# A change to a kernel

A Trainium2 kernel in raw Bass. Each change is traced through the code before it is run; then its result is given, and at the end why.

## The inputs

From the reference program:

~~~python
kernel_name = 'mk_rec_standalone_d1_rec_r8_9c95ec'
~~~

The reference program's inputs, by name, type and shape:

~~~text
r_keys: float32 [2048, 200, 64]
r_queries: float32 [2048, 1, 64]
r_mask: int32 [2048, 200]
L0_rec_W1: float32 [256, 80]
L0_rec_b1: float32 [80]
L0_rec_alpha1: float32 [80]
L0_rec_g1: float32 [80]
L0_rec_be1: float32 [80]
L0_rec_W2: float32 [80, 40]
L0_rec_b2: float32 [40]
L0_rec_alpha2: float32 [40]
L0_rec_g2: float32 [40]
L0_rec_be2: float32 [40]
L0_rec_W3: float32 [40, 1]
L0_rec_b3: float32 [1]
L0_rec_alpha3: float32 [1]
L0_rec_g3: float32 [1]
L0_rec_be3: float32 [1]
~~~

## The kernel

This version passes the check below. Parts that the changes do not touch are left out, as marked.

~~~python
from contextlib import ExitStack
import concourse.bass as bass
from concourse import mybir
F32 = mybir.dt.float32
I32 = mybir.dt.int32
ALU = mybir.AluOpType
ACT = mybir.ActivationFunctionType
P = 128
BATCHES, TOKENS, E = 2048, 200, 64
H1, H2 = 80, 40
EPS = 1e-8
TINY = 2.0 ** -40
BANK = 512
GROUPS = BATCHES // 8
COLS = 4 * TOKENS
RING = 4
BLOCKS = GROUPS // RING
RING_X = 8
BLOCKS_X = GROUPS // RING_X
MAIN = 64
REST = H1 - MAIN
MCOLS = 2 * H1
TILES_C = GROUPS // 2
FULL = 16
FULLS = TILES_C // FULL
RING_C = 4
UNITS = BATCHES // 32
RING_D = 4
POOL_B = 400
POOL_C = 240
CUT_B = 2 * COLS - POOL_B
CUT_C = 2 * COLS - POOL_C
X3_HALF = FULLS * TOKENS
CHUNKS = (96, 104)
CH = max(CHUNKS)
K_ID = 0
K_GA = K_ID + P
K_GB = K_GA + P
K_SA = K_GB + P
K_SB = K_SA + H1
K_G2 = K_SB + H1
K_S2 = K_G2 + P
K_G3 = K_S2 + 2 * H2
K_COLS = K_G3 + P
(Q_B1A, Q_B1B, Q_G1, Q_BE1, Q_AL1, Q_B2, Q_G2, Q_BE2, Q_AL2, Q_W3A, Q_W3B, Q_B3, Q_G3, Q_BE3,
 Q_AL3, Q_W2) = range(16)
Q_COLS = Q_W2 + H2
def mask_dice_attention(nc, keysT, keysU, queriesT, mask, w1, params, consts, x1_main, x1_rest, x2_dram, out):
    with ExitStack() as ctx:
        def sb(name, shape, dt=F32):
            return ctx.enter_context(nc.sbuf_tensor(name, shape, dt))
        def sem(name):
            return ctx.enter_context(nc.semaphore(name))
        def sems(name, n):
            return [sem(f"{name}{r}") for r in range(n)]
        psum = ctx.enter_context(nc.psum_tensor("psum", [P, 8, BANK], F32))
        con = sb("con", [P, K_COLS])
        par = sb("par", [P, Q_COLS])
        w1s = sb("w1s", [P, 4, H1])
        wA = sb("wA", [P, H1])
        wArest = sb("wArest", [P, 2 * REST])
        wB = sb("wB", [P, MCOLS])
        wD = sb("wD", [P, MCOLS])
        tmp = sb("tmp", [P, 16])
        w2d = sb("w2d", [P, 64])
        w3z = sb("w3z", [P, 62])
        sc1 = sb("sc1", [P, 4])
        sc2 = sb("sc2", [P, 4])
        sc3 = sb("sc3", [P, 4])
        n_ad = max(RING * (COLS + 4 * MCOLS + COLS) + 2 * 2 * TOKENS + 2 * (GROUPS * 4) + GROUPS,
                   RING_D * 2 * 4 * BANK + 2 * (BATCHES + 32) + RING_D * 2 * 64 + 2 * RING_D * BANK)
        n_bc = max(RING * (2 * COLS + COLS) + 12 * GROUPS,
                   2 * RING_C * 2 * COLS + 3 * FULLS * 2 * TOKENS)
        arena_ad = sb("arena_ad", [P, n_ad])
        arena_bc = sb("arena_bc", [P, n_bc])
        def cutter(arena):
            at = [0]
            def cut(n):
                at[0] += n
                return arena[:, at[0] - n:at[0]]
            return cut
        cut = cutter(arena_ad)
        keysA = cut(RING * COLS).rearrange("p (r n) -> p r n", r=RING)
        wM = cut(RING * 4 * MCOLS).rearrange("p (r j m) -> p r j m", r=RING, j=4)
        xMain = cut(RING * COLS).rearrange("p (r n) -> p r n", r=RING)
        xRest = cut(2 * 2 * TOKENS).rearrange("p (r n) -> p r n", r=2)
        qT = cut(GROUPS * 4)
        cMain = cut(GROUPS * 4)
        cRest = cut(GROUPS)
        cut = cutter(arena_ad)
        keysD = cut(RING_D * 2 * 4 * BANK).rearrange("p (r c t n) -> p r c t n", r=RING_D, c=2, t=4)
        sT = cut(2 * (BATCHES + 32)).rearrange("p (c n) -> p c n", c=2)
        sU = cut(RING_D * 2 * 64).rearrange("p (r c n) -> p r c n", r=RING_D, c=2)
        oD = cut(2 * RING_D * BANK).rearrange("p (s u n) -> p s u n", s=2, u=RING_D)
        x1 = cutter(arena_ad)(RING_X * 2 * COLS).rearrange("p (r n) -> p r n", r=RING_X)
        cut = cutter(arena_bc)
        h1 = cut(RING * 2 * COLS).rearrange("p (r n) -> p r n", r=RING)
        x2 = cut(RING * COLS).rearrange("p (r n) -> p r n", r=RING)
        stMain = cut(6 * 2 * GROUPS)
        stRest = cut(6 * GROUPS // 2)
        cut(2 * RING_C * COLS + 3 * FULLS * 2 * TOKENS - 3 * RING * COLS - 15 * GROUPS)
        st2 = cut(12 * GROUPS)
        cut = cutter(arena_bc)
        x2c = cut(RING_C * 2 * COLS).rearrange("p (r g n) -> p r g n", r=RING_C, g=2)
        x3 = cut(FULLS * 2 * TOKENS)
        s3 = cut(FULLS * 2 * TOKENS)
        maskF = cut(FULLS * 2 * TOKENS)
        maskI = s3.bitcast(I32)
        p2 = cut(RING_C * 2 * COLS).rearrange("p (r n) -> p r n", r=RING_C)
        st3 = sb("st3", [P, 6 * FULLS])
        const_loaded = sem("const_loaded")
        keysA_loaded = sems("keysA_loaded", RING)
        x1main_stored = sems("x1main_stored", RING)
        x1rest_stored = sems("x1rest_stored", 2)
        x1_loaded = sems("x1_loaded", RING_X)
        x2_stored = sems("x2_stored", RING)
        x2c_loaded = sems("x2c_loaded", RING_C)
        mask_loaded = sem("mask_loaded")
        keysD_loaded = sems("keysD_loaded", RING_D)
        out_stored = sems("out_stored", 2)
        small = sem("small")
        setup_done = sem("setup_done")
        c_ready = sem("c_ready")
        wM_built = sems("wM_built", RING)
        wM_scaled = sems("wM_scaled", RING)
        x1_done = sems("x1_done", RING)
        main_out = sems("main_out", 2)
        rest_out = sems("rest_out", 2)
        st_main_done = sems("st_main_done", RING)
        st_rest_done = sems("st_rest_done", 2)
        stat_in = sem("stat_in")
        stat_sum = sem("stat_sum")
        root_in = sem("root_in")
        root_out = sem("root_out")
        dice_ready = sem("dice_ready")
        p1_ready = sems("p1_ready", RING)
        h1_ready = sems("h1_ready", RING_X)
        y1_ready = sems("y1_ready", RING_X)
        pool_b = sem("pool_b")
        x2_done = sems("x2_done", RING)
        x2_out = sems("x2_out", RING)
        st2_done = sems("st2_done", RING)
        p2_ready = sems("p2_ready", RING_C)
        h2_ready = sems("h2_ready", RING_C)
        y2_ready = sems("y2_ready", RING_C)
        pool_c = sem("pool_c")
        mask_ready = sem("mask_ready")
        xm_ready = sem("xm_ready")
        x3_done = sems("x3_done", RING_C)
        x3_out = sem("x3_out")
        p3_ready = sem("p3_ready")
        s_ready = sem("s_ready")
        sT_done = sem("sT_done")
        sT_out = sems("sT_out", 2)
        sU_ready = sems("sU_ready", RING_D)
        o_done = sems("o_done", RING_D)
        o_out = sems("o_out", RING_D)
        def wait_reuse(eng, s, n):
            if not (isinstance(n, int) and n == 0):
                eng.wait_ge(s, n)
        block = ctx.enter_context(nc.Block())
        @block.sync
        def _(sp):
            sp.dma_start(con[:, :], consts).then_inc(const_loaded, 16)
            sp.dma_start(par[:, :], params).then_inc(const_loaded, 16)
            w1_v = w1.rearrange("(i e) c -> e i c", i=4)
            for h in range(2):
                sp.dma_start(w1s[64 * h:64 * h + 64, :, :], w1_v).then_inc(const_loaded, 16)
            sp.dma_start(qT, queriesT).then_inc(const_loaded, 16)
            def load_keys(i, r):
                sp.dma_start(keysA[:, r, :], keysT[bass.ds(RING * i + r, 1), :, :]
                             .rearrange("a p n -> (a p) n")).then_inc(keysA_loaded[r], 16)
            def store_x1(i, r):
                sp.wait_ge(main_out[r % 2], 2 * i + (r // 2 + 1))
                sp.dma_start(x1_main[bass.ds(RING * i + r, 1), :, :].rearrange("a p n -> (a p) n"),
                             xMain[:, r, :]).then_inc(x1main_stored[r], 16)
                if r % 2:
                    b = r // 2
                    sp.wait_ge(rest_out[b], i + 1)
                    sp.dma_start(x1_rest[bass.ds(2 * i + b, 1), :, :].rearrange("a p n -> (a p) n"),
                                 xRest[:, b, :]).then_inc(x1rest_stored[b], 16)
# ... lines 182 to 198 left out
            def load_x1(i, r):
                sp.dma_start(x1[0:MAIN, r, :].rearrange("c (h n) -> c h n", h=2),
                             x1_main[bass.ds(RING_X * i + r, 1), :, :]
                             .rearrange("a (h c) n -> (a c) h n", h=2)).then_inc(x1_loaded[r], 16)
                g = r % 2
                rest = x1_rest[bass.ds(RING_X // 2 * i + r // 2, 1), :, g * TOKENS:(g + 1) * TOKENS]
                for h in range(2):
                    sp.dma_start(x1[MAIN:H1, r, h * COLS:(h + 1) * COLS].rearrange("c (j t) -> c j t", j=4),
                                 rest.rearrange("a (j h c) t -> h (a c) j t", j=4, h=2)[h]
                                 ).then_inc(x1_loaded[r], 16)
            def store_x2(i, r):
                sp.wait_ge(x2_out[r % RING], 2 * i + (r // RING + 1))
                for h in range(2):
                    sp.dma_start(x2_dram[bass.ds(RING_X * i + r, 1), h * H2:(h + 1) * H2, :]
                                 .rearrange("a c n -> (a c) n"),
                                 x2[64 * h:64 * h + H2, r % RING, :]).then_inc(x2_stored[r % RING], 16)
            def blocks_b(i, first):
                for r in range(RING_X):
                    sp.wait_ge(h1_ready[r], i)
                    sp.wait_ge(y1_ready[r], i)
                    load_x1(i, r)
                    if r >= 2:
                        store_x2(i - 1, r - 2)
                    elif not first:
                        store_x2(i - 2, r + RING_X - 2)
            for r in range(RING_X):
                load_x1(0, r)
            blocks_b(1, True)
            with sp.Fori(2, BLOCKS_X) as i:
                blocks_b(i, False)
            for r in (RING_X - 2, RING_X - 1):
                store_x2(BLOCKS_X - 2, r)
            for r in range(RING_X):
                store_x2(BLOCKS_X - 1, r)
            for r in range(RING):
                sp.wait_ge(x2_stored[r], 32 * BLOCKS)
                sp.wait_ge(st2_done[r], BLOCKS)
            sp.dma_start(maskI, mask).then_inc(mask_loaded, 16)
            def load_x2(F, t):
                sp.dma_start(x2c[0:2 * H2, t % RING_C, :, :],
                             x2_dram[bass.ds(2 * (FULL * F + t), 2), :, :].rearrange("g c n -> c g n")
                             ).then_inc(x2c_loaded[t % RING_C], 16)
            def load_unit(i, r):
                for c, n in enumerate(CHUNKS):
                    sp.dma_start(keysD[0:n, r, c, :, :],
                                 keysU[bass.ds(RING_D * i + r, 1), c * CHUNKS[0]:c * CHUNKS[0] + n, :, :]
                                 .rearrange("a p t n -> (a p) t n")).then_inc(keysD_loaded[r], 16)
            for t in range(RING_C):
                load_x2(0, t)
            for r in range(RING_D):
                load_unit(0, r)
            for t in range(RING_C, FULL):
                sp.wait_ge(x3_done[t % RING_C], t // RING_C)
                load_x2(0, t)
            with sp.Fori(1, FULLS) as F:
                for t in range(FULL):
                    sp.wait_ge(x3_done[t % RING_C], (FULL // RING_C) * F + t // RING_C)
                    load_x2(F, t)
            def store_out(i, s):
                for b in range(8):
                    sp.dma_start(out[bass.ds(RING_D * i, RING_D), :, b, :].rearrange("u t e -> t u e"),
                                 oD[b:b + 97:32, s, :, E * b:E * b + E]).then_inc(out_stored[s], 16)
            def blocks_d(i, s):
                for r in range(RING_D):
                    sp.wait_ge(o_done[r], i)
                    load_unit(i, r)
                for r in range(RING_D):
                    sp.wait_ge(o_out[r], i)
                store_out(i - 1, s)
# ... lines 268 to 278 left out
        def _(pool):
            pool.wait_ge(setup_done, 1)
            def add_wB(i, r):
                pool.wait_ge(wM_scaled[r], i + 1)
                pool.tensor_tensor(wM[:, r, :, :], wM[:, r, :, :],
                                   wB[:, :].unsqueeze(1).broadcast_to([P, 4, MCOLS]),
                                   ALU.add).then_inc(wM_built[r], 1)
            with pool.Fori(0, BLOCKS) as i:
                for r in range(RING):
                    add_wB(i, r)
            beta1 = sc1[0:H1, 2:3].broadcast_to([H1, POOL_B])
            def gate1_pool(i, r):
                pool.wait_ge(p1_ready[r % RING], 2 * i + (r // RING + 1))
                y = h1[0:H1, r % RING, CUT_B:]
                pool.tensor_tensor(y, y, beta1, ALU.add).then_inc(pool_b, 1)
                pool.wait_ge(pool_b, RING_X * i + (r + 1))
                pool.tensor_tensor(y, y, x1[0:H1, r, CUT_B:], ALU.mult).then_inc(y1_ready[r], 1)
            with pool.Fori(0, BLOCKS_X) as i:
                for r in range(RING_X):
                    gate1_pool(i, r)
            beta2 = sc2[0:2 * H2, 2:3].broadcast_to([2 * H2, POOL_C])
            pool.wait_ge(mask_loaded, 16)
            pool.tensor_scalar(maskF, maskI, -1.0, 1.0, ALU.mult, ALU.add).then_inc(mask_ready, 1)
            with pool.Fori(0, FULLS) as F:
                for t in range(FULL):
                    q = t % RING_C
                    pool.wait_ge(p2_ready[q], (FULL // RING_C) * F + (t // RING_C + 1))
                    y = p2[0:2 * H2, q, CUT_C:]
                    pool.tensor_tensor(y, y, beta2, ALU.add).then_inc(pool_c, 1)
                    pool.wait_ge(pool_c, FULL * F + (t + 1))
                    pool.tensor_tensor(y, y, x2c[0:2 * H2, q, 1, CUT_C - COLS:], ALU.mult
                                       ).then_inc(y2_ready[q], 1)
            pool.wait_ge(x3_out, FULLS)
            pool.wait_ge(mask_ready, 1)
            for n in range(2):
                pool.tensor_tensor(maskF[:, n * X3_HALF:(n + 1) * X3_HALF], maskF[:, n * X3_HALF:(n + 1) * X3_HALF],
                                   x3[:, n * X3_HALF:(n + 1) * X3_HALF], ALU.mult).then_inc(xm_ready, 1)
        @block.tensor
        def _(pe):
            pe.wait_ge(setup_done, 1)
            half = GROUPS * 2
            for n in range(2):
                for h in range(2):
# ... lines 322 to 325 left out
            for j in range(4):
                last = pe.matmul(psum[32 * j:32 * j + 32, 2, 0:GROUPS], wArest[:, :], qj[:, j, :],
                                 start=True, stop=True)
            last.then_inc(c_ready, 1)
            pe.wait_ge(small, SMALL_C)
            def x1_group(i, r):
                s, b = r % 2, r // 2
# ... lines 333 to 341 left out
                for j in range(4):
                    last = pe.matmul(psum[32 * j:32 * j + 32, 4 + b, s * TOKENS:(s + 1) * TOKENS],
                                     wM[:, r, j, 2 * MAIN:MCOLS], keysA[:, r, j * TOKENS:(j + 1) * TOKENS],
                                     start=True, stop=True)
                last.then_inc(x1_done[r], 1)
            for r in range(RING):
                x1_group(0, r)
# ... lines 349 to 351 left out
            def averages(step, outs):
                pe.wait_ge(stat_in, step)
                for col, terms in outs:
                    for n, (k, m, v) in enumerate(terms):
                        last = pe.matmul(psum[0:m, 6, col:col + 1], con[:, k:k + m], tmp[:, v:v + 1],
                                         start=(n == 0), stop=(n == len(terms) - 1))
                last.then_inc(stat_sum, 1)
            def warm_up():
                for _ in range(4):
                    pe.matmul(psum[:, 7, :], con[:, 0:P], con[:, 0:BANK], start=True, stop=True)
            averages(1, [(0, [(K_GA, P, 0)]), (3, [(K_GB, P, 2)])])
            averages(2, [(1, [(K_SA, H1, 0), (K_SB, H1, 2)]), (2, [(K_SA, H1, 4), (K_SB, H1, 6)])])
            warm_up()
            pe.wait_ge(dice_ready, 1)
            def x2_group(i, r):
                q = r % RING
                wait_reuse(pe, x2_out[q], 2 * i + r // RING)
                pe.wait_ge(h1_ready[r], i + 1)
                for a in range(2):
                    for h in range(2):
                        c = h * COLS + a * (COLS // 2)
                        if c + COLS // 2 > CUT_B:
                            pe.wait_ge(y1_ready[r], i + 1)
                        last = pe.matmul(psum[64 * h:64 * h + 64, 2 * q + a, 0:COLS // 2], w2d[0:H1, :],
                                         h1[0:H1, q, c:c + COLS // 2], start=True, stop=True)
                last.then_inc(x2_done[q], 1)
            for r in range(RING_X):
                x2_group(0, r)
            with pe.Fori(1, BLOCKS_X) as i:
                for r in range(RING_X):
                    x2_group(i, r)
            averages(3, [(0, [(K_G2, P, 0)])])
            averages(4, [(1, [(K_S2, 2 * H2, 0)]), (2, [(K_S2, 2 * H2, 4)])])
            warm_up()
            pe.wait_ge(dice_ready, 2)
            def x3_full(F):
                wait_reuse(pe, x3_out, F)
                for t in range(FULL):
                    q = t % RING_C
                    pe.wait_ge(h2_ready[q], (FULL // RING_C) * F + (t // RING_C + 1))
                    for g in range(2):
                        for a in range(2):
                            ct = 2 * g + a
                            c = g * COLS + a * 2 * TOKENS
                            if ct == 3:
                                pe.wait_ge(y2_ready[q], (FULL // RING_C) * F + (t // RING_C + 1))
                            last = pe.matmul(psum[32 * ct:32 * ct + 32, 0, 0:2 * TOKENS],
                                             w3z[0:2 * H2, 30 - 2 * t:62 - 2 * t],
                                             p2[0:2 * H2, q, c:c + 2 * TOKENS],
                                             start=(t == 0), stop=(t == FULL - 1))
                    last.then_inc(x3_done[q], 1)
            x3_full(0)
            with pe.Fori(1, FULLS) as F:
                x3_full(F)
            averages(5, [(0, [(K_G3, P, 0)])])
            averages(6, [(1, [(K_G3, P, 4)])])
            for n in range(FULLS):
                pe.wait_ge(s_ready, n + 1)
                if n >= 2:
                    pe.wait_ge(sT_out[0], n)
                    pe.wait_ge(sT_out[1], n - 1)
                for par_ in range(2):
                    c0 = (2 * n + par_) * TOKENS
                    for c, m in enumerate(CHUNKS):
                        last = pe.transpose(psum[0:m, c + 2 * (n % 2), par_ * P:(par_ + 1) * P],
                                            s3[:, c0:c0 + m], con[:, K_ID:K_ID + P])
                        c0 += m
                last.then_inc(sT_done, 1)
            def unit_sums(i, r):
                pe.wait_ge(keysD_loaded[r], 32 * i + 32)
                wait_reuse(pe, o_out[r], i)
                pe.wait_ge(sU_ready[r], i + 1)
                for c, n in enumerate(CHUNKS):
                    for t in range(4):
                        last = pe.matmul(psum[32 * t:32 * t + 32, 4 + r, :], sU[0:n, r, c, 8 * t:8 * t + 32],
                                         keysD[0:n, r, c, t, :], start=(c == 0), stop=(c == 1))
                last.then_inc(o_done[r], 1)
            for r in range(RING_D):
                unit_sums(0, r)
# ... lines 431 to 434 left out
        def _(act):
            def root(n):
                act.wait_ge(root_in, n)
                act.activation(tmp[:, 9:10], tmp[:, 8:9], ACT.Sqrt).then_inc(root_out, 1)
            def scale_wD(i, r):
                wait_reuse(act, x1_done[r], i)
                act.wait_ge(setup_done, 1)
                for j in range(4):
                    last = act.activation(wM[:, r, j, :], wD[:, :], ACT.Identity, bias=0.0,
                                          scale=qT[:, bass.ds(4 * RING * i + 4 * r + j, 1)])
                last.then_inc(wM_scaled[r], 1)
            for r in range(RING):
                scale_wD(0, r)
# ... lines 448 to 452 left out
            def sigmoid1(i, r):
                q = r % RING
                act.wait_ge(x1_loaded[r], 48 * i + 48)
                wait_reuse(act, x2_done[q], 2 * i + r // RING)
                act.activation(h1[0:H1, q, :], x1[0:H1, r, :], ACT.Sigmoid, bias=sc1[0:H1, 1:2],
                               scale=sc1[0:H1, 0:1]).then_inc(p1_ready[q], 1)
            def x2_from_psum(i, r):
                q, use = r % RING, 2 * i + r // RING
                act.wait_ge(x2_done[q], use + 1)
                wait_reuse(act, x2_stored[q], 32 * use)
                wait_reuse(act, st2_done[q], use)
                act.activation(x2[:, q, :].rearrange("p (a n) -> p a n", a=2),
                               psum[:, 2 * q:2 * q + 2, 0:COLS // 2], ACT.Identity,
                               bias=par[:, Q_B2:Q_B2 + 1]).then_inc(x2_out[q], 1)
            for r in range(RING_X):
                sigmoid1(0, r)
                if r >= 2:
                    x2_from_psum(0, r - 2)
            with act.Fori(1, BLOCKS_X) as i:
                for r in range(RING_X):
                    sigmoid1(i, r)
                    x2_from_psum(i if r >= 2 else i - 1, (r - 2) % RING_X)
            for r in (RING_X - 2, RING_X - 1):
                x2_from_psum(BLOCKS_X - 1, r)
            root(2)
            act.wait_ge(dice_ready, 2)
            def sigmoid2(F):
                for t in range(FULL):
                    q = t % RING_C
                    act.wait_ge(x2c_loaded[q], 16 * ((FULL // RING_C) * F + (t // RING_C + 1)))
                    wait_reuse(act, x3_done[q], (FULL // RING_C) * F + t // RING_C)
                    act.activation(p2[0:2 * H2, q, :], x2c[0:2 * H2, q, :, :].rearrange("p g n -> p (g n)"),
                                   ACT.Sigmoid, bias=sc2[0:2 * H2, 1:2], scale=sc2[0:2 * H2, 0:1]
                                   ).then_inc(p2_ready[q], 1)
            sigmoid2(0)
            with act.Fori(1, FULLS) as F:
                sigmoid2(F)
            root(3)
# ... lines 491 to 497 left out
            for n in range(FULLS):
                act.wait_ge(sT_done, n + 1)
                act.copy(sT[0:m, 1, 2 * P * n:2 * P * (n + 1)], psum[0:m, 1 + 2 * (n % 2), 0:2 * P]
                         ).then_inc(sT_out[1], 1)
            act.wait_ge(sT_out[0], FULLS + 1)
            act.wait_ge(sT_out[1], FULLS)
            def unit_scores(i, r):
                wait_reuse(act, o_done[r], i)
                act.wait_ge(dice_ready, 3)
                for c, n in enumerate(CHUNKS):
                    last = act.copy(sU[0:n, r, c, 0:56], sT[0:n, c, bass.ds(32 * (RING_D * i + r), 56)])
                last.then_inc(sU_ready[r], 1)
            for r in range(RING_D):
                unit_scores(0, r)
# ... lines 512 to 515 left out
        def _(v):
            steps = [0]
            def link(ins):
                steps[0] += 1
                ins.then_inc(small, 1)
                v.wait_ge(small, steps[0])
            def col(k, rows=P):
                return tmp[0:rows, k:k + 1]
            v.wait_ge(const_loaded, 80)
            for t in (wB, wD, wArest, w2d, w3z, tmp):
                link(v.memset(t[:, :], 0.0))
            link(v.tensor_tensor(wA[:, :], w1s[:, 0, :], w1s[:, 2, :], ALU.add))
            for h in range(2):
                rows, main, at = slice(64 * h, 64 * h + 64), MAIN * h, REST * h
                link(v.tensor_copy(wArest[rows, at:at + REST], wA[rows, MAIN:H1]))
                for a, b, n in ((main, 0, MAIN), (2 * MAIN + at, MAIN, REST)):
                    link(v.tensor_tensor(wB[rows, a:a + n], w1s[rows, 1, b:b + n], w1s[rows, 2, b:b + n],
                                         ALU.subtract))
                    link(v.tensor_copy(wD[rows, a:a + n], w1s[rows, 3, b:b + n]))
            v.memset(tmp[:, 15:16], 0.0).then_inc(setup_done, 1)
            v.wait_ge(c_ready, 1)
            link(v.tensor_scalar(cMain.rearrange("p (a n) -> p a n", a=2), psum[:, 0:2, 0:2 * GROUPS],
# ... lines 538 to 540 left out
            def stats_main(i, r):
                v.wait_ge(main_out[r % 2], 2 * i + (r // 2 + 1))
                for a in range(2):
                    last = v.bn_stats(stMain[:, bass.ds(12 * (RING * i + r) + 6 * a, 6)],
                                      xMain[:, r, a * 2 * TOKENS:(a + 1) * 2 * TOKENS])
                last.then_inc(st_main_done[r], 1)
            def block_a(i):
                for r in range(RING):
# ... lines 549 to 553 left out
                    v.tensor_tensor(xMain[:, r, :].rearrange("p (a j t) -> p a j t", a=2, j=2),
                                    psum[:, 2 * s:2 * s + 2, 0:2 * TOKENS].rearrange("p a (j t) -> p a j t", j=2),
                                    c.unsqueeze(3).broadcast_to([P, 2, 2, TOKENS]),
                                    ALU.add).then_inc(main_out[s], 1)
                    if s == 1:
                        wait_reuse(v, x1rest_stored[b], 16 * i)
                        wait_reuse(v, st_rest_done[b], i)
                        c = cRest[:, bass.ds(RING * i + 2 * b, 2)]
                        v.tensor_tensor(xRest[:, b, :].rearrange("p (g t) -> p g t", g=2),
                                        psum[:, 4 + b, 0:2 * TOKENS].rearrange("p (g t) -> p g t", g=2),
                                        c.unsqueeze(2).broadcast_to([P, 2, TOKENS]),
                                        ALU.add).then_inc(rest_out[b], 1)
                    if r:
                        stats_main(i, r - 1)
# ... lines 568 to 575 left out
            def finish(layer, gamma, beta, sc):
                link(v.tensor_scalar(col(8), col(8), EPS, None, ALU.add))
                v.memset(tmp[:, 15:16], 0.0).then_inc(root_in, 1)
                v.wait_ge(root_out, layer)
                link(v.reciprocal(col(11), col(9)))
                link(v.tensor_tensor(col(12), col(11), col(11), ALU.mult))
                link(v.tensor_tensor(col(12), col(12), col(8), ALU.mult))
                link(v.tensor_scalar(col(12), col(12), -0.5, 1.5, ALU.mult, ALU.add))
                link(v.tensor_tensor(col(11), col(11), col(12), ALU.mult))
                link(v.tensor_tensor(sc[:, 0:1], col(11), par[:, gamma:gamma + 1], ALU.mult))
                link(v.tensor_tensor(col(12), col(10), sc[:, 0:1], ALU.mult))
                link(v.tensor_tensor(sc[:, 1:2], par[:, beta:beta + 1], col(12), ALU.subtract))
            def guarded(alpha, sc):
                link(v.tensor_scalar(col(12), par[:, alpha:alpha + 1], -1.0, 1.0, ALU.mult, ALU.add))
                link(v.tensor_scalar(col(13), col(12), 0.0, TINY, ALU.is_equal, ALU.mult))
                link(v.tensor_tensor(col(12), col(12), col(13), ALU.add))
                link(v.reciprocal(col(13), col(12)))
                link(v.tensor_tensor(sc[:, 2:3], col(13), par[:, alpha:alpha + 1], ALU.mult))
            def signal(s):
                v.memset(tmp[:, 15:16], 0.0).then_inc(s, 1)
            def spread(src_mean, src_var, avg, dst):
                link(v.tensor_tensor(col(7), col(src_mean), psum[:, 6, avg:avg + 1], ALU.subtract))
                link(v.tensor_tensor(col(7), col(7), col(7), ALU.mult))
                link(v.tensor_tensor(col(dst), col(7), col(src_var), ALU.add))
# ... lines 600 to 610 left out
            v.wait_ge(stat_sum, 2)
            link(v.tensor_copy(col(10, H1), psum[0:H1, 6, 1:2]))
            link(v.tensor_copy(col(8, H1), psum[0:H1, 6, 2:3]))
            finish(1, Q_G1, Q_BE1, sc1)
            guarded(Q_AL1, sc1)
            link(v.tensor_scalar(w2d[0:H1, 0:H2], par[0:H1, Q_W2:Q_W2 + H2], tmp[0:H1, 12:13], None, ALU.mult))
            signal(dice_ready)
            c0 = CUT_B
            def gate1(i, r):
                q = r % RING
                v.wait_ge(p1_ready[q], 2 * i + (r // RING + 1))
                v.scalar_tensor_tensor(out=h1[0:H1, q, 0:c0], in0=h1[0:H1, q, 0:c0], scalar=sc1[0:H1, 2:3],
                                       in1=x1[0:H1, r, 0:c0], op0=ALU.add, op1=ALU.mult
                                       ).then_inc(h1_ready[r], 1)
            def stats_x2(i, r):
                q = r % RING
                v.wait_ge(x2_out[q], 2 * i + (r // RING + 1))
                for a in range(2):
                    last = v.bn_stats(st2[:, bass.ds(12 * (RING_X * i + r) + 6 * a, 6)],
                                      x2[:, q, a * 2 * TOKENS:(a + 1) * 2 * TOKENS])
                last.then_inc(st2_done[q], 1)
            for r in range(RING_X):
                gate1(0, r)
                if r >= 3:
# ... lines 635 to 652 left out
            guarded(Q_AL2, sc2)
            link(v.tensor_scalar(w3z[0:2 * H2, 30:32], par[0:2 * H2, Q_W3A:Q_W3A + 2], tmp[0:2 * H2, 12:13],
                                 None, ALU.mult))
            signal(dice_ready)
            with v.Fori(0, FULLS) as F:
                for t in range(FULL):
                    q = t % RING_C
                    v.wait_ge(p2_ready[q], (FULL // RING_C) * F + (t // RING_C + 1))
                    v.scalar_tensor_tensor(out=p2[0:2 * H2, q, 0:CUT_C], in0=p2[0:2 * H2, q, 0:CUT_C],
                                           scalar=sc2[0:2 * H2, 2:3],
                                           in1=x2c[0:2 * H2, q, :, :].rearrange("p g n -> p (g n)")[:, 0:CUT_C],
                                           op0=ALU.add, op1=ALU.mult).then_inc(h2_ready[q], 1)
                v.wait_ge(x3_done[(FULL - 1) % RING_C], (FULL // RING_C) * F + FULL // RING_C)
                v.tensor_scalar(x3[:, bass.ds(2 * TOKENS * F, 2 * TOKENS)], psum[:, 0, 0:2 * TOKENS],
                                par[:, Q_B3:Q_B3 + 1], None, ALU.add).then_inc(x3_out, 1)
            v.wait_ge(x3_out, FULLS)
            for F in range(FULLS):
                link(v.bn_stats(st3[:, 6 * F:6 * F + 6], x3[:, 2 * TOKENS * F:2 * TOKENS * (F + 1)]))
            link(v.bn_aggr(tmp[:, 0:2], st3[:, :]))
            signal(stat_in)
            v.wait_ge(stat_sum, 5)
            link(v.tensor_copy(col(10), psum[:, 6, 0:1]))
            spread(0, 1, 0, 4)
            signal(stat_in)
# ... lines 677 to 682 left out
            for n in range(4):
# ... lines 684 to 686 left out
                v.scalar_tensor_tensor(out=s3[:, part], in0=s3[:, part], scalar=sc3[:, 2:3], in1=maskF[:, part],
                                       op0=ALU.add, op1=ALU.mult).then_inc(s_ready, 2)
            m = CHUNKS[0]
            v.memset(sT[:, :, BATCHES:BATCHES + 32], 0.0).then_inc(sT_out[0], 1)
            for n in range(FULLS):
                v.wait_ge(sT_done, n + 1)
                v.tensor_copy(sT[0:m, 0, 2 * P * n:2 * P * (n + 1)], psum[0:m, 2 * (n % 2), 0:2 * P]
                              ).then_inc(sT_out[0], 1)
            def sums_out(i2, s):
                for r in range(RING_D):
                    if r == 0:
                        wait_reuse(v, out_stored[s], 16 * 8 * i2)
                    v.wait_ge(o_done[r], 2 * i2 + (s + 1))
                    v.tensor_scalar(oD[:, s, r, :], psum[:, 4 + r, :], tmp[:, 12:13], None, ALU.mult
                                    ).then_inc(o_out[r], 1)
            for s in range(2):
                sums_out(0, s)
            with v.Fori(1, UNITS // RING_D // 2) as i2:
                for s in range(2):
                    sums_out(i2, s)
SMALL_C = 19
def kernel(**inputs):
    import numpy as np
    import concourse.bacc as bacc
    from concourse.bass_utils import run_bass_kernel_spmd as run
    f32 = np.float32
    a = {k: np.asarray(v) for k, v in inputs.items()}
    w = {k[len("L0_rec_"):]: v for k, v in a.items() if k.startswith("L0_rec_")}
    keys, queries, mask = a["r_keys"], a["r_queries"], a["r_mask"]
    keysT = np.ascontiguousarray(keys.reshape(GROUPS, 2, 4, TOKENS, E).transpose(0, 1, 4, 2, 3)
                                 ).reshape(GROUPS, P, COLS)
    queriesT = np.ascontiguousarray(queries.reshape(GROUPS, 2, 4, E).transpose(1, 3, 0, 2)).reshape(P, 4 * GROUPS)
    order = (8, 16, 2, 2, 2, 2)
    keysU = np.ascontiguousarray(
        keys.reshape(*order, TOKENS, E).transpose(0, 5, 2, 4, 1, 3, 6, 7)
        .reshape(UNITS, 4, 8, TOKENS, E).transpose(0, 3, 1, 2, 4)).reshape(UNITS, TOKENS, 4, BANK)
    maskU = np.ascontiguousarray(mask.reshape(*order, TOKENS).transpose(2, 4, 1, 3, 0, 5, 6)
                                 ).reshape(P, FULLS * 2 * TOKENS)
    par = np.zeros((P, Q_COLS), f32)
    par[:, Q_B1A] = np.tile(w["b1"][:MAIN], 2)
    par[:, Q_B1B] = np.tile(w["b1"][MAIN:], 8)
    for at, name in ((Q_G1, "g1"), (Q_BE1, "be1"), (Q_AL1, "alpha1")):
        par[:H1, at] = w[name]
    for h in range(2):
        par[64 * h:64 * h + H2, Q_B2] = w["b2"]
        par[H2 * h:H2 * h + H2, Q_W3A + h] = w["W3"][:, 0]
    for at, name in ((Q_G2, "g2"), (Q_BE2, "be2"), (Q_AL2, "alpha2")):
        par[:2 * H2, at] = np.tile(w[name], 2)
    for at, name in ((Q_B3, "b3"), (Q_G3, "g3"), (Q_BE3, "be3"), (Q_AL3, "alpha3")):
        par[:, at] = np.tile(w[name], P)
    par[:H1, Q_W2:] = w["W2"]
    con = np.zeros((P, K_COLS), f32)
    p = np.arange(P)
    chA, chB = p % MAIN, MAIN + p % REST
    ch2 = np.where(p % 64 < H2, p % 64, -1 - p)
    con[:, K_ID:K_ID + P] = np.eye(P)
    con[:, K_GA:K_GA + P] = (chA[:, None] == chA) / 2
    con[:, K_GB:K_GB + P] = (chB[:, None] == chB) / 8
    con[:, K_SA:K_SA + H1] = (chA[:, None] == np.arange(H1)) / 2
    con[:, K_SB:K_SB + H1] = (chB[:, None] == np.arange(H1)) / 8
    con[:, K_G2:K_G2 + P] = (ch2[:, None] == ch2) / 2
    con[:, K_S2:K_S2 + 2 * H2] = (ch2[:, None] == np.arange(2 * H2) % H2) / 2
    con[:, K_G3:K_G3 + P] = 1 / P
    nc = bacc.Bacc("TRN2", target_bir_lowering=False, num_devices=1)
    arrays, args = {}, []
    for name, x in (("keysT", keysT), ("keysU", keysU), ("queriesT", queriesT), ("mask", maskU),
                    ("w1", w["W1"]), ("params", par), ("consts", con)):
        arrays[name] = np.ascontiguousarray(x)
        args.append(nc.dram_tensor(name, x.shape, mybir.dt.from_np(x.dtype), kind="ExternalInput").ap())
    args.append(nc.dram_tensor("x1_main", (GROUPS, P, COLS), F32, kind="Internal").ap())
    args.append(nc.dram_tensor("x1_rest", (GROUPS // 2, P, 2 * TOKENS), F32, kind="Internal").ap())
    args.append(nc.dram_tensor("x2_dram", (GROUPS, 2 * H2, COLS), F32, kind="Internal").ap())
    args.append(nc.dram_tensor("out", (UNITS, 4, 8, E), F32, kind="ExternalOutput").ap())
    mask_dice_attention(nc, *args)
    got = run(nc, [arrays], core_ids=[0]).results[0]["out"]
    return np.ascontiguousarray(got.reshape(8, 2, 2, 2, 16, 2, E).transpose(0, 4, 2, 5, 3, 1, 6)
                                ).reshape(BATCHES, 1, E)
~~~

## The check

Each version is built for the chip and then run in the instruction-level simulator with its race detector on. The run must end, and the outputs must be finite and agree with the reference within bounds. A version can fail by a data race, a semaphore race, a deadlock, NaN or inf, wrong values, a read of memory that it has not written, or a refusal by the build. The simulator fills memory that was never written with NaN and refuses most reads of bytes that still belong to an earlier tile. The race detector takes semaphore waits and drains, with what follows from them, as order. Queue order serves between TensorE's matmuls and transposes, except in the row-tile case below; on another engine it does not order a compute instruction's write after an earlier compute instruction's read, whatever the distance. It also counts as data races, when nothing orders them, two engines on one PSUM bank and 32-partition quadrant, reads included; two matmuls from different row tiles of one tiling mode into one bank and quadrant; and two Pool instructions in which different Q7 cores both read or both write the same 16 partitions, the cores being counted from each operand's start partition. A wait on an engine's compute instruction covers its earlier compute instructions. Most reads of SBUF or PSUM bytes last written under another tensor's name are refused, padding included.

## Change 1, to the kernel above

~~~diff
--- before.py
+++ after.py
@@ -24,11 +24,12 @@
 FULL = 16
 FULLS = TILES_C // FULL
 RING_C = 4
+RING_Y = 8
 UNITS = BATCHES // 32
 RING_D = 4
 POOL_B = 400
 POOL_C = 240
-CUT_B = 2 * COLS - POOL_B
+CUT_B = COLS - POOL_B
 CUT_C = 2 * COLS - POOL_C
 X3_HALF = FULLS * TOKENS
 CHUNKS = (96, 104)
@@ -63,14 +64,15 @@
         wD = sb("wD", [P, MCOLS])
         tmp = sb("tmp", [P, 16])
         w2d = sb("w2d", [P, 64])
+        w2a = sb("w2a", [P, 64])
         w3z = sb("w3z", [P, 62])
         sc1 = sb("sc1", [P, 4])
         sc2 = sb("sc2", [P, 4])
         sc3 = sb("sc3", [P, 4])
+        n_x3 = FULLS * 2 * TOKENS
         n_ad = max(RING * (COLS + 4 * MCOLS + COLS) + 2 * 2 * TOKENS + 2 * (GROUPS * 4) + GROUPS,
-                   RING_D * 2 * 4 * BANK + 2 * (BATCHES + 32) + RING_D * 2 * 64 + 2 * RING_D * BANK)
-        n_bc = max(RING * (2 * COLS + COLS) + 12 * GROUPS,
-                   2 * RING_C * 2 * COLS + 3 * FULLS * 2 * TOKENS)
+                   RING_X * 2 * COLS, RING_D * 2 * 4 * BANK)
+        n_bc = (RING_Y + RING_C) * 2 * COLS + 3 * n_x3
         arena_ad = sb("arena_ad", [P, n_ad])
         arena_bc = sb("arena_bc", [P, n_bc])
         def cutter(arena):
@@ -89,24 +91,25 @@
         cRest = cut(GROUPS)
         cut = cutter(arena_ad)
         keysD = cut(RING_D * 2 * 4 * BANK).rearrange("p (r c t n) -> p r c t n", r=RING_D, c=2, t=4)
-        sT = cut(2 * (BATCHES + 32)).rearrange("p (c n) -> p c n", c=2)
-        sU = cut(RING_D * 2 * 64).rearrange("p (r c n) -> p r c n", r=RING_D, c=2)
-        oD = cut(2 * RING_D * BANK).rearrange("p (s u n) -> p s u n", s=2, u=RING_D)
         x1 = cutter(arena_ad)(RING_X * 2 * COLS).rearrange("p (r n) -> p r n", r=RING_X)
         cut = cutter(arena_bc)
         h1 = cut(RING * 2 * COLS).rearrange("p (r n) -> p r n", r=RING)
         x2 = cut(RING * COLS).rearrange("p (r n) -> p r n", r=RING)
         stMain = cut(6 * 2 * GROUPS)
         stRest = cut(6 * GROUPS // 2)
-        cut(2 * RING_C * COLS + 3 * FULLS * 2 * TOKENS - 3 * RING * COLS - 15 * GROUPS)
-        st2 = cut(12 * GROUPS)
         cut = cutter(arena_bc)
-        x2c = cut(RING_C * 2 * COLS).rearrange("p (r g n) -> p r g n", r=RING_C, g=2)
-        x3 = cut(FULLS * 2 * TOKENS)
-        s3 = cut(FULLS * 2 * TOKENS)
-        maskF = cut(FULLS * 2 * TOKENS)
+        x2c = cut(RING_Y * 2 * COLS).rearrange("p (r g n) -> p r g n", r=RING_Y, g=2)
+        s3 = cut(n_x3)
         maskI = s3.bitcast(I32)
+        x3 = cut(n_x3)
+        maskF = cut(n_x3)
         p2 = cut(RING_C * 2 * COLS).rearrange("p (r n) -> p r n", r=RING_C)
+        st2 = p2.rearrange("p r n -> p (r n)")[:, 0:12 * GROUPS]
+        cut = cutter(arena_bc)
+        sT = cut(2 * (BATCHES + 32)).rearrange("p (c n) -> p c n", c=2)
+        sU = cut(RING_D * 2 * 64).rearrange("p (r c n) -> p r c n", r=RING_D, c=2)
+        oD = arena_bc[:, RING_Y * 2 * COLS + n_x3:][:, 0:2 * RING_D * BANK].rearrange(
+            "p (s u n) -> p s u n", s=2, u=RING_D)
         st3 = sb("st3", [P, 6 * FULLS])
         const_loaded = sem("const_loaded")
         keysA_loaded = sems("keysA_loaded", RING)
@@ -114,7 +117,7 @@
         x1rest_stored = sems("x1rest_stored", 2)
         x1_loaded = sems("x1_loaded", RING_X)
         x2_stored = sems("x2_stored", RING)
-        x2c_loaded = sems("x2c_loaded", RING_C)
+        x2c_loaded = sems("x2c_loaded", RING_Y)
         mask_loaded = sem("mask_loaded")
         keysD_loaded = sems("keysD_loaded", RING_D)
         out_stored = sems("out_stored", 2)
@@ -136,13 +139,12 @@
         p1_ready = sems("p1_ready", RING)
         h1_ready = sems("h1_ready", RING_X)
         y1_ready = sems("y1_ready", RING_X)
-        pool_b = sem("pool_b")
         x2_done = sems("x2_done", RING)
         x2_out = sems("x2_out", RING)
         st2_done = sems("st2_done", RING)
         p2_ready = sems("p2_ready", RING_C)
-        h2_ready = sems("h2_ready", RING_C)
-        y2_ready = sems("y2_ready", RING_C)
+        h2_ready = sems("h2_ready", RING_Y)
+        y2_ready = sems("y2_ready", RING_Y)
         pool_c = sem("pool_c")
         mask_ready = sem("mask_ready")
         xm_ready = sem("xm_ready")
@@ -235,24 +237,27 @@
                 sp.wait_ge(st2_done[r], BLOCKS)
             sp.dma_start(maskI, mask).then_inc(mask_loaded, 16)
             def load_x2(F, t):
-                sp.dma_start(x2c[0:2 * H2, t % RING_C, :, :],
+                q = t % RING_Y
+                if not (isinstance(F, int) and t < RING_Y):
+                    use = (FULL // RING_Y) * F + t // RING_Y
+                    sp.wait_ge(h2_ready[q], use)
+                    sp.wait_ge(y2_ready[q], use)
+                sp.dma_start(x2c[0:2 * H2, q, :, :],
                              x2_dram[bass.ds(2 * (FULL * F + t), 2), :, :].rearrange("g c n -> c g n")
-                             ).then_inc(x2c_loaded[t % RING_C], 16)
+                             ).then_inc(x2c_loaded[q], 16)
             def load_unit(i, r):
                 for c, n in enumerate(CHUNKS):
                     sp.dma_start(keysD[0:n, r, c, :, :],
                                  keysU[bass.ds(RING_D * i + r, 1), c * CHUNKS[0]:c * CHUNKS[0] + n, :, :]
                                  .rearrange("a p t n -> (a p) t n")).then_inc(keysD_loaded[r], 16)
-            for t in range(RING_C):
+            for t in range(RING_Y):
                 load_x2(0, t)
             for r in range(RING_D):
                 load_unit(0, r)
-            for t in range(RING_C, FULL):
-                sp.wait_ge(x3_done[t % RING_C], t // RING_C)
+            for t in range(RING_Y, FULL):
                 load_x2(0, t)
             with sp.Fori(1, FULLS) as F:
                 for t in range(FULL):
-                    sp.wait_ge(x3_done[t % RING_C], (FULL // RING_C) * F + t // RING_C)
                     load_x2(F, t)
             def store_out(i, s):
                 for b in range(8):
@@ -286,13 +291,11 @@
             with pool.Fori(0, BLOCKS) as i:
                 for r in range(RING):
                     add_wB(i, r)
-            beta1 = sc1[0:H1, 2:3].broadcast_to([H1, POOL_B])
             def gate1_pool(i, r):
                 pool.wait_ge(p1_ready[r % RING], 2 * i + (r // RING + 1))
-                y = h1[0:H1, r % RING, CUT_B:]
-                pool.tensor_tensor(y, y, beta1, ALU.add).then_inc(pool_b, 1)
-                pool.wait_ge(pool_b, RING_X * i + (r + 1))
-                pool.tensor_tensor(y, y, x1[0:H1, r, CUT_B:], ALU.mult).then_inc(y1_ready[r], 1)
+                y = h1[0:H1, r % RING, :].rearrange("p (h n) -> p h n", h=2)[:, :, CUT_B:]
+                pool.tensor_tensor(y, y, x1[0:H1, r, :].rearrange("p (h n) -> p h n", h=2)[:, :, CUT_B:],
+                                   ALU.mult).then_inc(y1_ready[r], 1)
             with pool.Fori(0, BLOCKS_X) as i:
                 for r in range(RING_X):
                     gate1_pool(i, r)
@@ -306,8 +309,8 @@
                     y = p2[0:2 * H2, q, CUT_C:]
                     pool.tensor_tensor(y, y, beta2, ALU.add).then_inc(pool_c, 1)
                     pool.wait_ge(pool_c, FULL * F + (t + 1))
-                    pool.tensor_tensor(y, y, x2c[0:2 * H2, q, 1, CUT_C - COLS:], ALU.mult
-                                       ).then_inc(y2_ready[q], 1)
+                    pool.tensor_tensor(y, y, x2c[0:2 * H2, t % RING_Y, 1, CUT_C - COLS:], ALU.mult
+                                       ).then_inc(y2_ready[t % RING_Y], 1)
             pool.wait_ge(x3_out, FULLS)
             pool.wait_ge(mask_ready, 1)
             for n in range(2):
@@ -367,13 +370,18 @@
                 q = r % RING
                 wait_reuse(pe, x2_out[q], 2 * i + r // RING)
                 pe.wait_ge(h1_ready[r], i + 1)
+                x = (h1[0:H1, q, :], x1[0:H1, r, :])
                 for a in range(2):
+                    if a == 1:
+                        pe.wait_ge(y1_ready[r], i + 1)
                     for h in range(2):
                         c = h * COLS + a * (COLS // 2)
-                        if c + COLS // 2 > CUT_B:
-                            pe.wait_ge(y1_ready[r], i + 1)
-                        last = pe.matmul(psum[64 * h:64 * h + 64, 2 * q + a, 0:COLS // 2], w2d[0:H1, :],
-                                         h1[0:H1, q, c:c + COLS // 2], start=True, stop=True)
+                        pe.matmul(psum[64 * h:64 * h + 64, 2 * q + a, 0:COLS // 2], w2d[0:H1, :],
+                                  x[0][:, c:c + COLS // 2], start=True, stop=(a == 0))
+                for h in range(2):
+                    last = pe.matmul(psum[64 * h:64 * h + 64, 2 * q + 1, COLS // 2 - POOL_B:COLS // 2],
+                                     w2a[0:H1, :], x[1][:, h * COLS + CUT_B:(h + 1) * COLS],
+                                     start=False, stop=True)
                 last.then_inc(x2_done[q], 1)
             for r in range(RING_X):
                 x2_group(0, r)
@@ -388,13 +396,14 @@
                 wait_reuse(pe, x3_out, F)
                 for t in range(FULL):
                     q = t % RING_C
-                    pe.wait_ge(h2_ready[q], (FULL // RING_C) * F + (t // RING_C + 1))
+                    use = (FULL // RING_Y) * F + (t // RING_Y + 1)
+                    pe.wait_ge(h2_ready[t % RING_Y], use)
                     for g in range(2):
                         for a in range(2):
                             ct = 2 * g + a
                             c = g * COLS + a * 2 * TOKENS
                             if ct == 3:
-                                pe.wait_ge(y2_ready[q], (FULL // RING_C) * F + (t // RING_C + 1))
+                                pe.wait_ge(y2_ready[t % RING_Y], use)
                             last = pe.matmul(psum[32 * ct:32 * ct + 32, 0, 0:2 * TOKENS],
                                              w3z[0:2 * H2, 30 - 2 * t:62 - 2 * t],
                                              p2[0:2 * H2, q, c:c + 2 * TOKENS],
@@ -479,9 +488,10 @@
             def sigmoid2(F):
                 for t in range(FULL):
                     q = t % RING_C
-                    act.wait_ge(x2c_loaded[q], 16 * ((FULL // RING_C) * F + (t // RING_C + 1)))
+                    act.wait_ge(x2c_loaded[t % RING_Y], 16 * ((FULL // RING_Y) * F + (t // RING_Y + 1)))
                     wait_reuse(act, x3_done[q], (FULL // RING_C) * F + t // RING_C)
-                    act.activation(p2[0:2 * H2, q, :], x2c[0:2 * H2, q, :, :].rearrange("p g n -> p (g n)"),
+                    act.activation(p2[0:2 * H2, q, :],
+                                   x2c[0:2 * H2, t % RING_Y, :, :].rearrange("p g n -> p (g n)"),
                                    ACT.Sigmoid, bias=sc2[0:2 * H2, 1:2], scale=sc2[0:2 * H2, 0:1]
                                    ).then_inc(p2_ready[q], 1)
             sigmoid2(0)
@@ -522,7 +532,7 @@
             def col(k, rows=P):
                 return tmp[0:rows, k:k + 1]
             v.wait_ge(const_loaded, 80)
-            for t in (wB, wD, wArest, w2d, w3z, tmp):
+            for t in (wB, wD, wArest, w2d, w2a, w3z, tmp):
                 link(v.memset(t[:, :], 0.0))
             link(v.tensor_tensor(wA[:, :], w1s[:, 0, :], w1s[:, 2, :], ALU.add))
             for h in range(2):
@@ -614,13 +624,15 @@
             finish(1, Q_G1, Q_BE1, sc1)
             guarded(Q_AL1, sc1)
             link(v.tensor_scalar(w2d[0:H1, 0:H2], par[0:H1, Q_W2:Q_W2 + H2], tmp[0:H1, 12:13], None, ALU.mult))
+            link(v.tensor_scalar(w2a[0:H1, 0:H2], par[0:H1, Q_W2:Q_W2 + H2], par[0:H1, Q_AL1:Q_AL1 + 1], None,
+                                 ALU.mult))
             signal(dice_ready)
-            c0 = CUT_B
             def gate1(i, r):
                 q = r % RING
                 v.wait_ge(p1_ready[q], 2 * i + (r // RING + 1))
-                v.scalar_tensor_tensor(out=h1[0:H1, q, 0:c0], in0=h1[0:H1, q, 0:c0], scalar=sc1[0:H1, 2:3],
-                                       in1=x1[0:H1, r, 0:c0], op0=ALU.add, op1=ALU.mult
+                p = h1[0:H1, q, :].rearrange("p (h n) -> p h n", h=2)[:, :, 0:CUT_B]
+                x = x1[0:H1, r, :].rearrange("p (h n) -> p h n", h=2)[:, :, 0:CUT_B]
+                v.scalar_tensor_tensor(out=p, in0=p, scalar=sc1[0:H1, 2:3], in1=x, op0=ALU.add, op1=ALU.mult
                                        ).then_inc(h1_ready[r], 1)
             def stats_x2(i, r):
                 q = r % RING
@@ -660,8 +672,8 @@
                     v.wait_ge(p2_ready[q], (FULL // RING_C) * F + (t // RING_C + 1))
                     v.scalar_tensor_tensor(out=p2[0:2 * H2, q, 0:CUT_C], in0=p2[0:2 * H2, q, 0:CUT_C],
                                            scalar=sc2[0:2 * H2, 2:3],
-                                           in1=x2c[0:2 * H2, q, :, :].rearrange("p g n -> p (g n)")[:, 0:CUT_C],
-                                           op0=ALU.add, op1=ALU.mult).then_inc(h2_ready[q], 1)
+                                           in1=x2c[0:2 * H2, t % RING_Y, :, :].rearrange("p g n -> p (g n)")[:, 0:CUT_C],
+                                           op0=ALU.add, op1=ALU.mult).then_inc(h2_ready[t % RING_Y], 1)
                 v.wait_ge(x3_done[(FULL - 1) % RING_C], (FULL // RING_C) * F + FULL // RING_C)
                 v.tensor_scalar(x3[:, bass.ds(2 * TOKENS * F, 2 * TOKENS)], psum[:, 0, 0:2 * TOKENS],
                                 par[:, Q_B3:Q_B3 + 1], None, ALU.add).then_inc(x3_out, 1)
@@ -704,7 +716,7 @@
             with v.Fori(1, UNITS // RING_D // 2) as i2:
                 for s in range(2):
                     sums_out(i2, s)
-SMALL_C = 19
+SMALL_C = 20
 def kernel(**inputs):
     import numpy as np
     import concourse.bacc as bacc
~~~

### Trace

1. Hunks in order.
- Constants: `RING_Y = 8`; `CUT_B` goes from 1200 to 400 and now counts within an 800-column half.
- Memory: new `w2a`; sizes `n_ad` and `n_bc` change; `sT`, `sU`, `oD` move to `arena_bc`; `s3`, `x3`, `st2` are placed anew.
- Semaphores: `x2c_loaded`, `h2_ready`, `y2_ready` have 8 entries; `pool_b` is gone.
- SP: `load_x2` waits on `h2_ready` and `y2_ready` instead of `x3_done`.
- Pool: `gate1_pool` is one multiply over columns 400..799 of each half; phase C indexes `t % RING_Y`.
- PE: `x2_group` adds two matmuls with `w2a` reading `x1`, accumulating in bank 2q+1; `x3_full` uses ring 8.
- ACT and Vector: `sigmoid2`, `gate1` and the phase C gate are re-indexed; `w2a` is zeroed and filled; `SMALL_C = 20`.

2. Space. `n_ad` = max(12064, 12800, 16384) = 16384 floats. `n_bc` = 12*1600 + 9600 = 28800 floats. The old sizes were 25152 and 22400, so the arenas shrink from 47552 to 45184 floats, and `w2a` adds 64. This fits.

3. `SMALL_C`. Links before the C copies: 7 memsets, 1 for `wA`, 2*(1+4) = 10 in the h loop, making 18. The `cMain` link and its left out partner for `cRest` would make 20, just as the same count with 6 memsets gave 19. The constant agrees.

4. Offsets in `arena_bc`: `x2c` 0..12800, `s3` 12800..16000, `x3` 16000..19200, `maskF` 19200..22400, `p2` 22400..28800, `st2` 22400..25472. In phase B, `h1` is 0..6400, `x2` 6400..9600, `stMain` 9600..12672, `stRest` 12672..13440. Does the first `x2c` or `maskI` DMA hit live data? SP first waits `x2_stored[r]` at 32*64 and `st2_done[r]` at 64. These follow the last `x2_out`, hence `x2_done`, hence all `h1` reads; and Vector's layer 1 statistics precede its `dice_ready`, ahead of `st2_done`. Closed. `p2` over `st2`: `sigmoid2` runs after `act.wait_ge(dice_ready, 2)`, signalled by linked Vector work after the aggregation. Closed, as far as printed.

5. The `x2c` ring. `load_x2(0, 8)` waits `h2_ready[0]` >= 1 and `y2_ready[0]` >= 1; F=1, t=0 waits 2; F=7, t=15 waits 2*7+1 = 15 on slot 7, whose 16th load it is. Readers of the slot are ACT (before `p2_ready`), Vector and Pool. Both gates wait `p2_ready`, so ACT's read is covered too. PE does not read `x2c`. ACT waits 16*(2F + t//8 + 1), and loads of one slot are ordered through the gates, so counts do not mix. No cycle: PE waits the same 2F + t//8 + 1 and the slot of `p2` stays guarded by `x3_done[q]`. Closed.

6. Tail aliases. `sT` 0..4160 and `sU` 4160..4672 lie over `x2c` slots 0 to 2. Vector's memset of `sT` comes after it waited the last `x3_done`, which covers Vector, Pool and ACT reads through `h2_ready`, `y2_ready` and `p2_ready`. ACT's copies wait `sT_done`. `oD` 16000..20096 lies over `x3` and the start of `maskF`. Vector's `sums_out` comes after `v.wait_ge(sT_done, 8)`, which follows `s_ready` = 8 and so the gate reads of `maskF`; Pool's reads of `x3` end in `xm_ready`, whose wait is presumably in the left out lines 684 to 686. All are parts of one tensor name. No fault is shown.

7. Arithmetic of the new gate. Before: (p + α/g)·x times W2·g, with g the guarded 1-α. Now columns 400..799 get p·x with W2·g plus x with W2·α, the same value. Columns: a=0 covers 0..399, wholly Vector; a=1 covers 400..799, wholly Pool, behind `pe.wait_ge(y1_ready[r], i + 1)`. The extra matmul writes columns 0..400 of bank 2q+1 and reads `h * COLS + 400:(h + 1) * COLS`. Correct.

8. PSUM flags. In bank 2q+1 the starts are on partitions 0-63 (h=0) and 64-127 (h=1). The Trainium skill's PSUM page says a starting matmul clears the bits of the bank only on the quadrants it writes, so h=1 does not clear h=0's bits, and the `start=False` matmuls accumulate. K is 80 rows in each, with no change of row tile. `w2a` is filled by a linked instruction before `signal(dice_ready)`, and its unused columns 40..63 are zeroed. Closed.

9. The new reader of `x1`. PE now reads `x1[0:H1, r, ...]`. Who holds off the next load into that slot? SP's code is
`sp.wait_ge(h1_ready[r], i)`, `sp.wait_ge(y1_ready[r], i)`, `load_x1(i, r)`.
Those semaphores are raised by Vector and Pool when they finish gating, and they are exactly what PE itself waits for before its own reads. For i=1, r=0: `h1_ready[0]` = 1 and `y1_ready[0]` = 1 release both SP's DMA into slot 0 and PE's group (0, 0), whose `w2a` matmuls read columns 400..799 and 1200..1599 of slot 0.

10. Might another wait order them indirectly? Before `load_x1(1, 0)` SP has waited nothing in phase B about PE. At r=3, SP has passed `store_x2(0, 0)`, which waits `x2_out[0]` >= 1 and covers PE's group 0 only, not group 3. A middle trip, i=16, r=5: the preceding store is `store_x2(15, 2)`, so PE's group (15, 5) is not covered. At r=0 the preceding store is of (i-2, 7), older still. ACT's `x2_done` waits reach back four groups: `sigmoid1(0, r)` waits group r-4. So `p1_ready`, and the gates behind it, never imply x2_done of group r itself. The last trip, i=31, is the same.

11. Does the DMA touch the bytes? `load_x1` writes rows 0:64 over both halves and rows 64:80 over both halves of slot r, so it covers all PE reads. The DMA page of the skill gives the completion semaphore as the ordering a kernel author has, and no semaphore runs here from PE to SP. Before the change PE read only `h1`, so the two waits named every `x1` reader after ACT; now they omit one.

12. Remaining places. Pool's single multiply needs no `pool_b`, for nothing reads an earlier Pool result. `h1` reuse is held by `x2_done[q]` in `sigmoid1`. `keysD` over `x1` is behind `x2_stored`, which covers PE.

13. Forecast. The layout, ring and PSUM changes close. The `x1` slot does not: a DMA write for block i and the PE reads of block i-1 have nothing between them, from the first trip on every slot. The detector needs only the missing order, so this is met ahead of any wrong value from late reads. A data race is expected.

Verdict before the run: it fails with a data race (chance of passing: 3 in 100).

### Result

The version failed with a data race.

~~~text
RaceCondition: Single-core race (core 0)
READ(arena_ad) without proper synchronization with prior op WRITE(arena_ad) that updates x1_loaded0 to 64, but this READ only waited on x1_loaded0 >= 48. The prior op is SDMA packets on HWDGE queue of SP (qSPDynamicHW) engines 0,1,2,3,4,5,6,7,8,9,10,11,12,13,14,15 (#669 on engine 0).
Prior Instruction I-202 :  SP DMACopy wait:S[y1_ready0]>=1 out=[dt.float32@arena_ad_set:[[16384, 64], [800, 2], [1, 800]]] in=[dt.float32@x1_main_set+819200:[[800, 64], [51200, 2], [1, 800]]] queue=qSPDynamicHW mode=Copy oob_is_err=True cce_op=AluOpType.bypass single_packet=False ant_dge_precooked=False  update:S[x1_loaded0]+=16
Current Instruction I-1362 :  PE Matmult out=[dt.float32@psum_set+512:[[4096, 64], [1, 400]]] in=[dt.float32@arena_ad_set+400:[[16384, 80], [1, 400]], dt.float32@w2a_set:[[64, 80], [1, 64]]] start_tensor_calc=False stop_tensor_calc=True tile_size=(128, 64) tile_position=(0, 0) 
~~~

## Trying a fix

Step 9 found this. I-202 is `load_x1(1, 0)`: source offset 819200 is 8 * 128 * 800, group 8, raising `x1_loaded0` to 64. I-1362 is the `w2a` matmul reading slot 0 at column 400. A repair must make SP wait for PE's `x2_done`.

~~~diff
--- before.py
+++ after.py
@@ -219,4 +219,5 @@
                     sp.wait_ge(h1_ready[r], i)
                     sp.wait_ge(y1_ready[r], i)
+                    sp.wait_ge(x2_done[r % RING], 2 * (i - 1) + (r // RING + 1))
                     load_x1(i, r)
                     if r >= 2:
~~~

The count is that of group (i-1, r): 1 for i=1, r=0 and 2 for r=4, so every PE read of the slot precedes its reload. The added risk is a cycle, but that group needs only loads already issued and stores at least seven groups back, while SP has issued stores up to three groups back. The phase C ring and the aliases appear closed; the left-out lines remain a small risk. Chance of passing: 88 in 100.

The patched version passed the check.

The pass confirms that the added wait orders each reload after PE's last reads of the slot; it was not run on a chip. The patch cures the fault. It gives up the overlap of a slot's reload with its matmuls. "A repair must make SP wait for PE's `x2_done`" is too strong: `x2_out`, raised after it, would order them too. The two older waits are now implied.

## Why change 1 failed

A slot may be refilled only after its last reader, and a semaphore that this reader itself awaits does not show that it has read. SP issues the reload, so the order after that read must be in place before SP issues it. Before the change, PE read only `h1`, which `x2_done` guards in `sigmoid1`.

A chip could be harmed too (not run): the skill's architecture page calls unsynchronised concurrent access to the same memory a real hazard.

The trace in hindsight. The forecast was right, and step 9 decided it. Step 10 holds two slips that do not alter its conclusion. "At r=0 the preceding store is of (i-2, 7)" is false: `load_x1(i, 0)` comes before that trip's stores, so the preceding one is (i-2, 5) from r=7, for i of 2 or more. "ACT's `x2_done` waits reach back four groups" is false as a limit: `x2_from_psum(0, r - 3)` precedes `sigmoid1(0, r)`, so they reach back three, still not r itself. Step 3 rested partly on left-out lines, and step 6 guessed at the wait on `xm_ready`. The patched version passed with those parts unchanged, which settles both doubts for the simulator.

To carry over. When a change makes an engine read a ring buffer that it did not read before, check that the refill is ordered after that engine's last read, by a wait on it or on something that follows it, not merely for the gates which that engine itself awaits.
